# Two macaron layers: expert FFN with scan, channel mix with splat attention

A Trainium2 kernel in raw Bass, and a series of changes to it. Each change is traced through the code, then its result is given.

The tokens stay in SBUF as `x`, in chunks of 512, and `N_SLOT` slots each run the expert feed-forward of one chunk as `STEPS` steps. In each step TensorE fills a `z` bank, ScalarE applies Silu into `h`, GpSimd copies `h` into `h_hi`, the Vector engine writes the remainder into `h_lo`, and TensorE multiplies both parts into a `y` bank. The mixers and the second layer's blocks run as side work at fixed steps of the slots, first by `A_PE`, `A_ACT`, `A_DVE` and `A_POOL`, later by the matching `T_` lists, which the last chunk runs after the final slot. The side work shares the PSUM bank `SA`, and the router and gate work shares `SF`; each use has a number, and counts on `sa_written`, `sa_read`, `sf_written` and `sf_read` hand the bank over. All ordering between engines comes from hand-written semaphore waits, many with values computed from a loop register.

## The inputs

The reference program's inputs, by name, type and shape:

~~~text
L0_attn_x: float32 [8, 256, 128]
L0_attn_gamma: float32 [128]
L0_attn_beta: float32 [128]
L0_attn_W_in: float32 [128, 256]
L0_attn_conv_w: float32 [3, 1, 128]
L0_attn_conv_b: float32 [128]
L0_attn_W_xp: float32 [128, 64]
L0_attn_W_Bg: float32 [128, 16]
L0_attn_W_Cg: float32 [128, 16]
L0_attn_W_dt: float32 [64, 128]
L0_attn_b_dt: float32 [128]
L0_attn_W_Bp: float32 [16, 128]
L0_attn_W_Cp: float32 [16, 128]
L0_attn_A: float32 [128]
L0_attn_D_skip: float32 [128]
L0_attn_W_out: float32 [128, 128]
L0_ffn_Wr1: float32 [128, 32]
L0_ffn_br1: float32 [32]
L0_ffn_Wr2: float32 [32, 8]
L0_ffn_br2: float32 [8]
L0_ffn_Ws1: float32 [128, 512]
L0_ffn_bs1: float32 [512]
L0_ffn_Ws2: float32 [512, 128]
L0_ffn_bs2: float32 [128]
L0_ffn_We1: float32 [8, 128, 512]
L0_ffn_be1: float32 [8, 512]
L0_ffn_We2: float32 [8, 512, 128]
L0_ffn_be2: float32 [8, 128]
L1_attn_splat_positions: float32 [64, 128]
L1_attn_splat_log_scales: float32 [64]
L1_attn_splat_amplitudes: float32 [64]
L1_attn_Wv: float32 [128, 128]
L1_attn_Wo: float32 [128, 128]
L1_ffn_W_r: float32 [128, 128]
L1_ffn_W_k: float32 [128, 128]
L1_ffn_W_v: float32 [128, 128]
L1_ffn_mu_r: float32 [128]
L1_ffn_mu_k: float32 [128]
~~~

## The kernel

This version passes the check below. Parts that the changes do not touch are left out, as marked.

~~~python
from contextlib import ExitStack
import concourse.bass as bass
from concourse import mybir
ALU = mybir.AluOpType
ACT = mybir.ActivationFunctionType
AX = mybir.AxisListType
F32 = mybir.dt.float32
F32R = mybir.dt.float32r
U32 = mybir.dt.uint32
P = 128
CHUNK = 512
TILES = CHUNK // P
SEQ = 256
SEQS = CHUNK // SEQ
EPS = 1e-5
EPS_ATTN = 1e-8
LOOKAHEAD = 3
Z_BANKS = 4
H_BUFS = 3
Y_BANKS = 2
SF_PREP = ["T", "R", "L", "W"]
SF_FULL = ["b0", "b1", "b2", "T", "b3", "R", "b4", "L", "b5", "b6", "b7", "W"]
SF_LAST = [f"b{q}" for q in range(8)]
SA_SETUP = ["cols", "small", "ffn1", "products"]
SA_A = ["T", "xb", "z", "dt", "B", "C", "out"]
SA_R = ["T", "k", "r", "v"]
SA_L = ["T", "xp", "Et", "MT", "B", "sum", "out"]
def macaron_kernel(nc, d, out):
    x_in = d["L0_attn_x"]
    C = x_in.shape[2]
    N_TOK = x_in.shape[0] * x_in.shape[1]
    N_CHUNK = N_TOK // CHUNK
    E, _, I = d["L0_ffn_We1"].shape
    RH = d["L0_ffn_Wr1"].shape[1]
    Q = E + 1
    IT = I // P
    STEPS = Q * IT
    N_SLOT = 2 * N_CHUNK
    RK, DS = d["L0_attn_W_dt"].shape[0], d["L0_attn_W_Bp"].shape[0]
    S = d["L1_attn_splat_positions"].shape[0]
    assert C == P and x_in.shape[1] == SEQ and E == 8 and STEPS % Z_BANKS == 0 and STEPS % H_BUFS == 0
    with ExitStack() as ctx:
        def sb(name, shape, dt=F32):
            return ctx.enter_context(nc.sbuf_tensor(name, shape, dt))
        def sem(name):
            return ctx.enter_context(nc.semaphore(name))
        def bank(name):
            return ctx.enter_context(nc.psum_tensor(name, [P, CHUNK], F32))
# ... lines 49 to 83 left out
        ROWS = IT * Q + Q + 11
# ... lines 85 to 117 left out
        SF, SA = bank("SF"), bank("SA")
# ... lines 119 to 140 left out
        def col(name, i=0):
            return cols[:, at[name] + i:at[name] + i + 1]
        def col_of(name, k):
            return cols[:, at[name] + k:at[name] + k + 1]
        x_loaded = [sem(f"x_loaded{c}") for c in range(N_CHUNK)]
# ... lines 146 to 151 left out
        setup_act = sem("setup_act")
        f_bn, f_stats, f_rstd_in, f_rstd_done, f_xh_done = (sem(n) for n in (
            "f_bn", "f_stats", "f_rstd_in", "f_rstd_done", "f_xh_done"))
        s_bn, s_stats, s_rstd_steps, s_rstd_done, s_xh_done = (sem(n) for n in (
            "s_bn", "s_stats", "s_rstd_steps", "s_rstd_done", "s_xh_done"))
        sf_written, sf_read = sem("sf_written"), sem("sf_read")
        sa_written, sa_read = sem("sa_written"), sem("sa_read")
        xT_hi_made, wT_hi_made = sem("xT_hi_made"), sem("wT_hi_made")
        gate_step, gate_exp, gate_ratio, gate_diff, gate_w = (sem(n) for n in (
            "gate_step", "gate_exp", "gate_ratio", "gate_diff", "gate_w"))
        z_ready, h_ready, hi_ready, lo_ready, y_step = (sem(n) for n in (
            "z_ready", "h_ready", "hi_ready", "lo_ready", "y_step"))
        y_read, acc_added, accT_ready = sem("y_read"), sem("acc_added"), sem("accT_ready")
        a_res, a_mid, a_conv, a_act, a_soft, a_relu, a_delta, a_decay, a_drive, a_scan, a_y, a_gated = (sem(n) for n in (
            "a_res", "a_mid", "a_conv", "a_act", "a_soft", "a_relu", "a_delta", "a_decay", "a_drive",
            "a_scan", "a_y", "a_gated"))
        r_prev, r_mixed, r_sq, r_prod, r_done = (sem(n) for n in ("r_prev", "r_mixed", "r_sq", "r_prod", "r_done"))
        l_sq_done, l_exp, l_gs, l_rec = (sem(n) for n in ("l_sq_done", "l_exp", "l_gs", "l_rec"))
        stored = sem("stored")
        wait_carried = sem("wait_carried")
        def wait(eng, s, value):
            if not isinstance(value, int) or value > 0:
                eng.wait_ge(s, value)
        def wait_apart(eng, s, value):
            wait(eng, s, value)
            if not isinstance(value, int):
                eng.sem_inc(wait_carried, 1)
        def sf_at(s, use):
            if isinstance(s, int) and s == -1:
                return SF_PREP.index(use)
            order = SF_LAST if isinstance(s, int) and s == N_SLOT - 1 else SF_FULL
            return len(SF_FULL) * s + len(SF_PREP) + order.index(use)
        SA_A0 = len(SA_SETUP)
        SA_T0 = SA_A0 + N_CHUNK * len(SA_A)
        SA_T = 2 * len(SA_R) + len(SA_L)
        def sa_setup(use):
            return SA_SETUP.index(use)
        def sa_a(j, use):
            return j * len(SA_A) + SA_A0 + SA_A.index(use)
        def sa_r(j, o, use):
            return j * SA_T + SA_T0 + o * (len(SA_R) + len(SA_L)) + SA_R.index(use)
        def sa_l(j, use):
            return j * SA_T + SA_T0 + len(SA_R) + SA_L.index(use)
# ... lines 195 to 198 left out
        def tile(a, t):
            return a[:, t * P:(t + 1) * P]
        def prepared(s):
            return sf_at(s - 1, "T") + 1
# ... lines 203 to 208 left out
        def _(sp):
            tok = x_in.rearrange("b s c -> (b s) c").rearrange("(c t p) f -> c p t f", p=P, t=TILES)
            def load_x(c):
                sp.dma_start(x[:, c * CHUNK:(c + 1) * CHUNK].rearrange("p (t f) -> p t f", f=C), tok[c])\
                    .then_inc(x_loaded[c], 16)
            def load_expert(q):
                w1 = d["L0_ffn_Ws1"] if q == 0 else d["L0_ffn_We1"][q - 1]
                w2 = d["L0_ffn_Ws2"] if q == 0 else d["L0_ffn_We2"][q - 1]
                sp.dma_start(w1_raw[:, q, :], w1).then_inc(w_loaded[q], 16)
                sp.dma_start(w2_raw[:, q, :, :], w2.rearrange("(i p) c -> p i c", p=P)).then_inc(w_loaded[q], 16)
            load_x(0)
            load_expert(0)
            for r, n, view in row_loads:
                sp.dma_start(rows[r:r + n, :], view).then_inc(rows_loaded, 16)
            load_expert(1)
            load_x(1)
            load_expert(2)
            load_expert(3)
            load_x(2)
            load_x(3)
            for q in range(4, Q):
                load_expert(q)
            res = out.rearrange("b s c -> (b s) c").rearrange("(c t p) f -> c p t f", p=P, t=TILES)
            for c in range(N_CHUNK):
                sp.wait_ge(r_done, 2 * c + 2)
                sp.dma_start(res[c], x[:, c * CHUNK:(c + 1) * CHUNK].rearrange("p (t f) -> p t f", f=C))\
                    .then_inc(stored, 16)
            sp.wait_ge(stored, 16 * N_CHUNK)
        SIDE_LOADS = [
            (w_in[:, :], d["L0_attn_W_in"]), (w_xp[:, :], d["L0_attn_W_xp"]), (w_bg[:, :], d["L0_attn_W_Bg"]),
            (w_cg[:, :], d["L0_attn_W_Cg"]), (w_dt[:, :], d["L0_attn_W_dt"]), (w_bp[:, :], d["L0_attn_W_Bp"]),
            (w_cp[:, :], d["L0_attn_W_Cp"]), (w_out[:, :], d["L0_attn_W_out"]),
            (ffn_raw[:, 0, :], d["L1_ffn_W_k"]), (ffn_raw[:, 1, :], d["L1_ffn_W_r"]),
            (ffn_raw[:, 2, :], d["L1_ffn_W_v"]), (ffn_raw[:, 3, :], d["L1_attn_Wv"]), (wo[:, :], d["L1_attn_Wo"]),
            (pos[:, :], d["L1_attn_splat_positions"]),
            (logs[:, :], d["L1_attn_splat_log_scales"].rearrange("(a b) -> a b", b=1)),
            (amp[:, :], d["L1_attn_splat_amplitudes"].rearrange("(a b) -> a b", b=1)),
        ]
        @block.gpsimd
        def _(pool):
            made = 0
            def const(ins):
                nonlocal made
                made += 1
                ins.then_inc(consts_made, 1)
                pool.wait_ge(consts_made, made)
            const(pool.memset(ident[:, :], 0.0))
            const(pool.affine_select(out=ident[:, :], in_=ident[:, :], compare_op=ALU.not_equal, fill=1.0, base=0,
                                     pattern=[[-1, P]], channel_multiplier=1))
            const(pool.memset(mhalf_exp[:, :], -0.5))
            const(pool.memset(wr1_raw[:, RH:P], 0.0))
            const(pool.memset(r1[RH:RH + 1, :], 1.0))
            const(pool.iota(expert_no_i[:, :], pattern=[[1, E]], base=0, channel_multiplier=0))
            const(pool.memset(sel_raw[:, :, :], 0.0))
            for off in (0, 32):
                const(pool.affine_select(out=sel_raw[:, :, :], in_=sel_raw[:, :, :], compare_op=ALU.not_equal,
                                         fill=1.0, base=-off, pattern=[[-1, E], [0, P]], channel_multiplier=1))
            const(pool.memset(zero_row[:, :], 0.0))
            const(pool.memset(xb_pad[:, :, :], 0.0))
            const(pool.memset(xT_pad[:, :, :], 0.0))
            const(pool.memset(nhalf[:, :], -0.5))
            for dst, src in ((wr1_raw[:, 0:RH], d["L0_ffn_Wr1"]), (wr2[0:RH, :], d["L0_ffn_Wr2"]),
                             (wr2[RH:RH + 1, :], d["L0_ffn_br2"].rearrange("(a b) -> a b", a=1)),
                             (br1[:, :], d["L0_ffn_br1"].rearrange("(a b) -> a b", b=1))):
                pool.dma_start(dst, src).then_inc(router_loaded, 16)
            def f_rstd_of(n):
                wait_apart(pool, f_stats, n + 1)
                pool.tensor_scalar(f_rstd[:, :], f_mv[:, :, 1], EPS, None, ALU.add).then_inc(f_rstd_in, 1)
                wait(pool, f_rstd_in, n + 1)
                pool.tensor_tensor(f_rstd[:, :], f_rstd[:, :], mhalf_exp[:, :], ALU.pow).then_inc(f_rstd_done, 1)
            def hi(s, k):
                n = s * STEPS + k
                wait(pool, h_ready, n + 1)
                wait_apart(pool, y_step, n + 1 - H_BUFS)
                pool.tensor_copy(h_hi[k % H_BUFS][:, :], h[k % H_BUFS][:, :]).then_inc(hi_ready, 1)
            def add(s, q):
                wait(pool, y_read, s * (Q + 1) + q + 1)
                wait(pool, acc_added, s * E + q - 1)
                pool.tensor_tensor(acc[:, :], acc[:, :], weighted[q % 2][:, :], ALU.add).then_inc(acc_added, 1)
            def split_hi(q):
                pool.wait_ge(w_loaded[q], 32)
                pool.tensor_copy(w1_hi[:, q, :], w1_raw[:, q, :]).then_inc(w_hi_made, 1)
                pool.tensor_copy(w2_hi[:, q, :, :], w2_raw[:, q, :, :]).then_inc(w_hi_made, 1)
            def a_rstd(j):
# ... lines 293 to 295 left out
                wait(pool, s_rstd_steps, n + 1)
                pool.tensor_tensor(s_r1[:, :], s_r1[:, :], mhalf_exp[:, :], ALU.pow).then_inc(s_rstd_steps, 1)
                wait(pool, s_rstd_steps, n + 2)
                pool.tensor_tensor(s_v2[:, :], s_r1[:, :], s_r1[:, :], ALU.mult).then_inc(s_rstd_steps, 1)
# ... lines 300 to 303 left out
                wait(pool, s_rstd_steps, n + 5)
                pool.tensor_tensor(s_v2[:, :], s_v2[:, :], mhalf_exp[:, :], ALU.pow).then_inc(s_rstd_steps, 1)
                wait(pool, s_rstd_steps, n + 6)
                pool.tensor_tensor(s_r2[:, :], s_v2[:, :], s_r1[:, :], ALU.mult).then_inc(s_rstd_done, 1)
            def a_residual(j):
                wait(pool, s_xh_done, j + 1)
                pool.tensor_tensor(xs(j), xs(j), a_xh1[:, :], ALU.add).then_inc(a_res, 1)
            def a_conv_mid(j):
                wait_apart(pool, sa_read, sa_a(j, "xb") + 1)
                pool.tensor_scalar(a_c[:, :].rearrange("p (b s) -> p b s", b=SEQS), xb_pad[:, :, 1:SEQ + 1],
                                   col("conv_w", 1), col("conv_b"), ALU.mult, ALU.add).then_inc(a_mid, 1)
            def a_relu_u(j):
                wait_apart(pool, sa_read, sa_a(j, "dt") + 1)
                pool.tensor_scalar(a_dl[:, :], a_u[:, :], 0.0, None, ALU.max).then_inc(a_relu, 1)
            def a_delta_sum(j):
                wait(pool, a_soft, 3 * j + 3)
                wait(pool, a_relu, j + 1)
                pool.tensor_tensor(a_dl[:, :], a_dl[:, :], a_l[:, :], ALU.add).then_inc(a_delta, 1)
            def a_drive_x(j):
                wait(pool, sa_read, sa_a(j, "B") + 1)
                wait(pool, a_act, j + 1)
                pool.tensor_tensor(a_dB[:, :], a_dB[:, :], a_xact[:, :], ALU.mult).then_inc(a_drive, 1)
            def a_gate(j):
                wait(pool, a_y, j + 1)
                wait(pool, sa_read, sa_a(j, "z") + 1)
                pool.tensor_tensor(a_h[:, :], a_h[:, :], a_sz[:, :], ALU.mult).then_inc(a_gated, 1)
            A_POOL = [(5, a_rstd), (7, a_residual), (14, a_conv_mid), (20, a_relu_u), (23, a_delta_sum),
                      (26, a_drive_x), (31, a_gate)]
            def t_rstd(j, o):
                n = 6 * N_CHUNK + (j * 3 + o) * 1
                wait_apart(pool, s_stats, N_CHUNK + j * 3 + o + 1)
                pool.tensor_scalar(s_r1[:, :], s_mv[:, :, 1], EPS, None, ALU.add).then_inc(s_rstd_steps, 1)
                wait(pool, s_rstd_steps, n + 1)
                pool.tensor_tensor(s_r1[:, :], s_r1[:, :], mhalf_exp[:, :], ALU.pow).then_inc(s_rstd_done, 1)
            def r_shift(o2):
                def work(j):
                    wait_apart(pool, sa_read, sa_r(j, o2, "T") + 1)
                    prev = xT_pad[:, :, 0:SEQ]
                    for n, dst in ((0, r_tk), (1, r_tr)):
                        pool.tensor_scalar(dst[:, :].rearrange("p (b s) -> p b s", b=SEQS), prev,
                                           one_mu[:, n:n + 1], None, ALU.mult).then_inc(r_prev, 1)
                return work
            def r_square(o2):
                def work(j):
                    wait(pool, sa_read, sa_r(j, o2, "k") + 1)
                    pool.tensor_tensor(r_ka[:, :], r_rk[:, :], r_rk[:, :], ALU.mult).then_inc(r_sq, 1)
                return work
            def l_square(j):
                wait(pool, sa_read, sa_l(j, "T") + 1)
                pool.tensor_tensor(l_sq[:, :], l_xT[:, :], l_xT[:, :], ALU.mult).then_inc(l_sq_done, 1)
            T_POOL = [(5, lambda j: t_rstd(j, 0)), (8, r_shift(0)), (11, r_square(0)),
                      (16, lambda j: t_rstd(j, 1)), (18, l_square),
                      (28, lambda j: t_rstd(j, 2)), (30, r_shift(1)), (33, r_square(1))]
            def slot(s, prep, side):
                for k in range(STEPS):
                    hi(s, k)
                    if k == 1 and not (isinstance(s, int) and s == 0):
                        add(s - 1, E)
                    if k % IT == 1 and 2 <= k // IT:
                        add(s, k // IT - 1)
                    if prep and k == 8:
                        f_rstd_of(s + 1)
                    if isinstance(s, int) and s == 0 and k % IT == 2 and k // IT + 2 < Q:
                        split_hi(k // IT + 2)
                    if side == "A":
                        at_step(A_POOL, k, s - 1)
                    if side == "T":
                        at_step(T_POOL, k, s - (N_CHUNK + 1))
            pool.wait_ge(router_loaded, 16 * 4)
            pool.tensor_copy(wr1_hi[:, :], wr1_raw[:, :]).then_inc(router_hi, 1)
            f_rstd_of(0)
            split_hi(0)
            split_hi(1)
            slot(0, True, None)
            with pool.Fori(1, N_CHUNK + 1) as s:
                slot(s, True, "A")
            with pool.Fori(N_CHUNK + 1, N_SLOT - 1) as s:
                slot(s, True, "T")
            slot(N_SLOT - 1, False, "T")
            add(N_SLOT - 1, E)
            for _, work in T_POOL:
                work(N_CHUNK - 1)
        @block.scalar
        def _(act):
            for dst, src in SIDE_LOADS:
                act.dma_start(dst, src).then_inc(side_loaded, 16)
            def silu(s, k):
                n = s * STEPS + k
                wait(act, z_ready, n + 1)
                wait(act, lo_ready, n + 1 - H_BUFS)
                act.activation(h[k % H_BUFS][:, :], z[k % Z_BANKS][:, :], ACT.Silu,
                               bias=col_of("bs1", k)).then_inc(h_ready, 1)
            def spread(s, q):
                wait(act, sf_written, sf_at(s, f"b{q}") + 1)
                wait(act, y_read, s * (Q + 1) + (q if q >= 2 else q - 2))
                act.activation(w_bc[q % 2][:, :], SF[:, :], ACT.Copy).then_inc(sf_read, 1)
            def router_relu(n):
                wait(act, sf_written, sf_at(n - 1, "R") + 1)
                act.activation(r1[0:RH, :], SF[0:RH, :], ACT.Relu, bias=br1[:, :]).then_inc(sf_read, 1)
            def gate_exponent(n):
                wait(act, sf_read, sf_at(n - 1, "L") + 1)
                act.activation(ex[:, :, :], lg[:, :, :], ACT.Exp).then_inc(gate_exp, 1)
            def gate_ratio_of(n):
                wait(act, gate_diff, n + 1)
                act.activation(ratio[:, :], diff[:, :], ACT.Exp, scale=0.5).then_inc(gate_ratio, 1)
            def a_silu_z(j):
                wait(act, sa_written, sa_a(j, "z") + 1)
                act.activation(a_sz[:, :], SA[:, :], ACT.Silu).then_inc(sa_read, 1)
            def a_silu_x(j):
                wait(act, a_conv, 2 * j + 2)
                act.activation(a_xact[:, :], a_c[:, :], ACT.Silu).then_inc(a_act, 1)
            def a_softplus(j):
                wait(act, sa_read, sa_a(j, "dt") + 1)
                act.activation(a_l[:, :], a_u[:, :], ACT.Abs).then_inc(a_soft, 1)
                wait(act, a_soft, 3 * j + 1)
                act.activation(a_l[:, :], a_l[:, :], ACT.Exp, scale=-1.0).then_inc(a_soft, 1)
                wait(act, a_soft, 3 * j + 2)
                act.activation(a_l[:, :], a_l[:, :], ACT.Ln, bias=1.0).then_inc(a_soft, 1)
            def a_decay_of(j):
                wait(act, a_delta, j + 1)
                act.activation(a_dA[:, :], a_dl[:, :], ACT.Exp, scale=col("A")).then_inc(a_decay, 1)
            A_ACT = [(16, a_silu_z), (18, a_silu_x), (21, a_softplus), (24, a_decay_of)]
            def r_evac(o2):
                def work(j):
                    wait(act, sa_written, sa_r(j, o2, "T") + 1)
                    act.activation(xT_pad[:, :, 1:SEQ + 1], SA[:, :].rearrange("p (b s) -> p b s", b=SEQS),
                                   ACT.Copy).then_inc(sa_read, 1)
                return work
            def r_relu(o2):
                def work(j):
                    wait(act, sa_written, sa_r(j, o2, "k") + 1)
                    act.activation(r_rk[:, :], SA[:, :], ACT.Relu).then_inc(sa_read, 1)
                return work
            def r_sigmoid(o2):
                def work(j):
                    wait(act, sa_written, sa_r(j, o2, "r") + 1)
                    act.activation(r_rr[:, :], SA[:, :], ACT.Sigmoid).then_inc(sa_read, 1)
                return work
            def l_evac(j):
                wait(act, sa_written, sa_l(j, "T") + 1)
                act.activation(l_xT[:, :], SA[:, :], ACT.Copy).then_inc(sa_read, 1)
# ... lines 445 to 449 left out
            def l_evac_E(j):
                wait(act, sa_written, sa_l(j, "Et") + 1)
                act.activation(l_Et[:, 0:TILES * S], SA[:, 0:TILES * S], ACT.Copy).then_inc(sa_read, 1)
            T_ACT = [(8, r_evac(0)), (11, r_relu(0)), (12, r_sigmoid(0)),
                     (17, l_evac), (20, l_gauss), (22, l_evac_E),
                     (30, r_evac(1)), (33, r_relu(1)), (34, r_sigmoid(1))]
            def slot(s, prep, side):
                for k in range(STEPS):
                    silu(s, k)
                    if prep and k == 16:
                        router_relu(s + 1)
                    if k % IT == 3 and k // IT < E:
                        spread(s, k // IT)
                    if prep and k == 21:
                        gate_exponent(s + 1)
                    if prep and k == 24:
                        gate_ratio_of(s + 1)
                    if side == "A":
                        at_step(A_ACT, k, s - 1)
                    if side == "T":
                        at_step(T_ACT, k, s - (N_CHUNK + 1))
# ... lines 471 to 477 left out
            slot(0, True, None)
            with act.Fori(1, N_CHUNK + 1) as s:
                slot(s, True, "A")
            with act.Fori(N_CHUNK + 1, N_SLOT - 1) as s:
                slot(s, True, "T")
            slot(N_SLOT - 1, False, "T")
            for _, work in T_ACT:
                work(N_CHUNK - 1)
        @block.vector
        def _(dve):
            def norm_stats(c, stat, mv, bn, stats, count):
                for t in range(TILES):
                    last = dve.bn_stats(stat[:, t, :], xs(c, t))
                last.then_inc(bn, 1)
                wait_apart(dve, bn, count + 1)
                for t in range(TILES):
                    last = dve.bn_aggr(mv[:, t, :], stat[:, t, :])
                last.then_inc(stats, 1)
            def norm_apply(c, dst, mv, rstd):
                for t in range(TILES):
                    last = dve.tensor_scalar(tile(dst, t), xs(c, t), mv[:, t, 0:1], rstd[:, t:t + 1],
                                             ALU.subtract, ALU.mult)
                return last
            def chunk_of(n):
                return n % N_CHUNK if isinstance(n, int) else n & (N_CHUNK - 1)
            def f_moments(n):
                norm_stats(chunk_of(n), f_stat, f_mv, f_bn, f_stats, n)
            def f_norm(n):
                wait(dve, f_rstd_done, n + 1)
                norm_apply(chunk_of(n), f_xh, f_mv, f_rstd).then_inc(f_xh_done, 1)
# ... lines 508 to 514 left out
            GATE = 16
# ... lines 516 to 560 left out
                dve.tensor_tensor(w_tok[:, :, :], pickw[0][:, :, :], pickw[1][:, :, :], ALU.add).then_inc(gate_w, 1)
                dve.tensor_scalar(lg_max[:, :], lg_max[:, :], 0.0, None, ALU.mult).then_inc(gate_step, 2)
            def gate_split(n):
                wait(dve, sf_written, sf_at(n - 1, "W") + 1)
                dve.tensor_copy(wT[0:E, :], SF[0:E, :]).then_inc(wT_hi_made, 1)
                wait(dve, wT_hi_made, n + 1)
                dve.tensor_tensor(wT[32:32 + E, :], SF[0:E, :], wT[0:E, :].bitcast(F32), ALU.subtract)\
                    .then_inc(sf_read, 1)
            def lo(s, k):
                wait(dve, hi_ready, s * STEPS + k + 1)
                dve.tensor_tensor(h_lo[k % H_BUFS][:, :], h[k % H_BUFS][:, :], h_hi[k % H_BUFS][:, :].bitcast(F32),
                                  ALU.subtract).then_inc(lo_ready, 1)
            def combine(s, q):
                wait(dve, y_step, s * STEPS + IT * (q + 1))
                if q == 0:
                    dve.tensor_scalar(acc[:, :], y[0][:, :], col("bs2"), None, ALU.add).then_inc(y_read, 1)
                    return
                wait(dve, sf_read, sf_at(s, f"b{q - 1}") + 1)
                wait(dve, acc_added, s * E + q - 2)
                dve.scalar_tensor_tensor(weighted[q % 2][:, :], y[q % Y_BANKS][:, :], col_of("bs2", q),
                                         w_bc[(q - 1) % 2][:, :], ALU.add, ALU.mult).then_inc(y_read, 1)
            def finish(s):
                wait(dve, accT_ready, s + 1)
                dve.scalar_tensor_tensor(xs(chunk_of(s)), y[1][:, :], 0.5, xs(chunk_of(s)), ALU.mult, ALU.add)\
                    .then_inc(y_read, 1)
            def split_lo(q):
                wait(dve, w_hi_made, 2 * q + 1)
# ... lines 588 to 598 left out
            def setup_ffn1():
                dve.wait_ge(sa_written, sa_setup("ffn1") + 1)
                dve.tensor_copy(ffnT[:, :, :], SA[:, :].rearrange("p (a b) -> p a b", a=4)).then_inc(sa_read, 1)
            def setup_products():
                dve.wait_ge(sa_written, sa_setup("products") + 1)
                dve.tensor_copy(prod[:, :, :], SA[:, :].rearrange("p (a b) -> p a b", a=4)).then_inc(sa_read, 1)
# ... lines 605 to 607 left out
                dve.tensor_scalar(one_mu[:, 1:2], col("mu_r"), -1.0, 1.0, ALU.mult, ALU.add)
                dve.tensor_tensor(amp2[:, :], amp[:, :], amp[:, :], ALU.mult)
                dve.tensor_tensor(pos_sq[:, :], pos[:, :], pos[:, :], ALU.mult).then_inc(dve_consts, 1)
                dve.wait_ge(dve_consts, 3)
                dve.tensor_reduce(nhalf_p2[:, :], pos_sq[:, :], AX.X, ALU.add).then_inc(dve_consts, 1)
                dve.wait_ge(dve_consts, 4)
                dve.tensor_scalar(nhalf_p2[:, :], nhalf_p2[:, :], -0.5, None, ALU.mult).then_inc(dve_consts, 1)
            SETUP_DVE = [(8, setup_small), (11, setup_ffn1), (14, setup_scalars), (17, setup_products)]
            def a_moments(j):
                wait_apart(dve, y_read, (Q + 1) * (j + 1))
                dve.wait_ge(w_split, 2 * Q)
                norm_stats(j, s_stat, s_mv, s_bn, s_stats, j)
            def a_norm(j):
                wait(dve, s_rstd_done, j + 1)
                norm_apply(j, a_xh2, s_mv, s_r2)
                norm_apply(j, a_xh1, s_mv, s_r1).then_inc(s_xh_done, 1)
            def a_affine(j):
                wait(dve, sa_written, sa_a(j, "T") + 1)
                dve.tensor_scalar(a_xnT[:, :], SA[:, :], col("gamma"), col("beta"), ALU.mult, ALU.add)\
                    .then_inc(sa_read, 1)
            def a_pad(j):
                wait(dve, sa_written, sa_a(j, "xb") + 1)
                dve.tensor_copy(xb_pad[:, :, 1:SEQ + 1], SA[:, :].rearrange("p (b s) -> p b s", b=SEQS))\
                    .then_inc(sa_read, 1)
            def a_conv_sides(j):
                c = a_c[:, :].rearrange("p (b s) -> p b s", b=SEQS)
                wait(dve, a_mid, j + 1)
                dve.scalar_tensor_tensor(c, xb_pad[:, :, 0:SEQ], col("conv_w", 0), c, ALU.mult, ALU.add)\
                    .then_inc(a_conv, 1)
                wait(dve, a_conv, 2 * j + 1)
                dve.scalar_tensor_tensor(c, xb_pad[:, :, 2:SEQ + 2], col("conv_w", 2), c, ALU.mult, ALU.add)\
                    .then_inc(a_conv, 1)
            def a_dt(j):
                wait(dve, sa_written, sa_a(j, "dt") + 1)
                dve.tensor_scalar(a_u[:, :], SA[:, :], col("b_dt"), None, ALU.add).then_inc(sa_read, 1)
            def a_times_B(j):
                wait(dve, sa_written, sa_a(j, "B") + 1)
                wait(dve, a_delta, j + 1)
                dve.tensor_tensor(a_dB[:, :], SA[:, :], a_dl[:, :], ALU.mult).then_inc(sa_read, 1)
            def a_recurrence(j):
                wait(dve, a_drive, j + 1)
                wait(dve, a_decay, j + 1)
                for b in range(SEQS):
                    last = dve.tensor_tensor_scan(a_h[:, b * SEQ:(b + 1) * SEQ], a_dA[:, b * SEQ:(b + 1) * SEQ],
                                                  a_dB[:, b * SEQ:(b + 1) * SEQ], 0.0, ALU.mult, ALU.add)
                last.then_inc(a_scan, 1)
            def a_times_C(j):
                wait(dve, sa_written, sa_a(j, "C") + 1)
                wait(dve, a_scan, j + 1)
                dve.tensor_tensor(a_h[:, :], SA[:, :], a_h[:, :], ALU.mult).then_inc(sa_read, 1)
                wait(dve, sa_read, sa_a(j, "C") + 1)
                dve.scalar_tensor_tensor(a_h[:, :], a_xact[:, :], col("D"), a_h[:, :], ALU.mult, ALU.add)\
                    .then_inc(a_y, 1)
            def a_add(j):
                wait(dve, sa_written, sa_a(j, "out") + 1)
                wait(dve, a_res, j + 1)
                dve.tensor_tensor(xs(j), SA[:, :], xs(j), ALU.add).then_inc(sa_read, 1)
            A_DVE = [(4, a_moments), (6, a_norm), (9, a_affine), (12, a_pad), (15, a_conv_sides), (20, a_dt),
                     (25, a_times_B), (28, a_recurrence), (30, a_times_C), (35, a_add)]
            def t_moments(j, o, before):
                before(j)
                norm_stats(j, s_stat, s_mv, s_bn, s_stats, N_CHUNK + j * 3 + o)
            def t_norm(j, o, dst):
                wait(dve, s_rstd_done, N_CHUNK + j * 3 + o + 1)
                norm_apply(j, dst, s_mv, s_r1).then_inc(s_xh_done, 1)
            def r_first(j):
                wait_apart(dve, y_read, (Q + 1) * (j + N_CHUNK + 1))
                wait(dve, sa_read, SA_T0)
            def r_mix(o2):
                def work(j):
                    now = xT_pad[:, :, 1:SEQ + 1]
                    for n, (t, dst, mu) in enumerate(((r_tk, r_xk, "mu_k"), (r_tr, r_xr, "mu_r"))):
                        wait(dve, r_prev, 4 * j + 2 * o2 + n + 1)
                        dve.scalar_tensor_tensor(dst[:, :].rearrange("p (b s) -> p b s", b=SEQS), now, col(mu),
                                                 t[:, :].rearrange("p (b s) -> p b s", b=SEQS), ALU.mult, ALU.add)\
                            .then_inc(r_mixed, 1)
                return work
            def r_out(o2):
                def work(j):
                    wait(dve, sa_written, sa_r(j, o2, "v") + 1)
                    wait(dve, sa_read, sa_r(j, o2, "r") + 1)
                    dve.tensor_tensor(r_t[:, :], SA[:, :], r_rr[:, :], ALU.mult).then_inc(sa_read, 1)
                    wait(dve, sa_read, sa_r(j, o2, "v") + 1)
                    dve.scalar_tensor_tensor(xs(j), r_t[:, :], 0.5, xs(j), ALU.mult, ALU.add).then_inc(r_done, 1)
# ... lines 692 to 705 left out
            def l_sums(j):
                wait(dve, sa_written, sa_l(j, "sum") + 1)
                dve.tensor_scalar(den[:, :], SA[:, 0:TILES], EPS_ATTN, None, ALU.add).then_inc(sa_read, 1)
                wait(dve, sa_read, sa_l(j, "sum") + 1)
                dve.reciprocal(rden[:, :], den[:, :]).then_inc(l_rec, 1)
            def l_out(j):
# ... lines 712 to 717 left out
            T_DVE = [(4, lambda j: t_moments(j, 0, r_first)), (6, lambda j: t_norm(j, 0, r_xh)), (9, r_mix(0)),
# ... lines 719 to 724 left out
            def slot(s, prep, side):
                first = isinstance(s, int) and s == 0
                for k in range(STEPS):
                    lo(s, k)
                    if k == 1 and not first:
                        combine(s - 1, E)
                    if k == 3 and not first:
                        finish(s - 1)
                    if k % IT == 1 and 1 <= k // IT:
                        combine(s, k // IT - 1)
                    if first and k % IT == 3 and k // IT + 2 < Q:
                        split_lo(k // IT + 2)
                    if prep:
                        if k == 7:
                            if first:
                                for c in range(1, N_CHUNK):
                                    dve.wait_ge(x_loaded[c], 16)
                            elif side == "A":
                                wait_apart(dve, sa_read, sa_a(s - 1, "T"))
                            else:
                                wait(dve, sa_read, SA_T0)
                            f_moments(s + 1)
                        if k == 9:
                            f_norm(s + 1)
                        if k == 13:
                            f_split(s + 1)
                        if k == 20:
                            gate_logits(s + 1)
                        if k == 22:
                            gate_top(s + 1)
                        if k == 26:
                            gate_weights(s + 1)
                        if k == 34:
                            gate_split(s + 1)
                    if first:
                        at_step(SETUP_DVE, k)
                    if side == "A":
                        at_step(A_DVE, k, s - 1)
                    if side == "T":
                        at_step(T_DVE, k, s - (N_CHUNK + 1))
            dve.wait_ge(x_loaded[0], 16)
            f_moments(0)
            f_norm(0)
            dve.wait_ge(consts_made, 13)
            dve.tensor_copy(expert_no[:, :], expert_no_i[:, :])
            dve.tensor_copy(sel[:, :, :], sel_raw[:, :, :])
            dve.tensor_copy(wT[:, :], zero_row[:, :]).then_inc(dve_consts, 1)
            f_split(0)
            dve.wait_ge(sa_written, sa_setup("cols") + 1)
# ... lines 774 to 783 left out
            split_lo(1)
            dve.tensor_copy(lg_max[:, 0:1], ident[:, 0:1]).then_inc(dve_consts, 1)
            slot(0, True, None)
            with dve.Fori(1, N_CHUNK + 1) as s:
# ... lines 788 to 796 left out
        def _(pe):
            def parity(s):
                return s % 2 if isinstance(s, int) else s & 1
# ... lines 800 to 803 left out
            def z_tile(s, k):
# ... lines 805 to 807 left out
                if isinstance(s, int) and s == 0 and i == 0:
                    pe.wait_ge(w_split, 2 * q + 1)
                wait(pe, h_ready, s * STEPS + k + 1 - Z_BANKS)
                par = parity(s)
                three(z[k % Z_BANKS][:, :], w1_hi[:, q, i * P:(i + 1) * P], w1_lo[:, q, i * P:(i + 1) * P],
                      xT_hi[:, par, :], xT_lo[:, par, :], True, True).then_inc(z_ready, 1)
            def y_tile(s, k):
# ... lines 815 to 817 left out
                if i == 0:
                    wait(pe, y_read, s * (Q + 1) + q + 1 - Y_BANKS)
                wait(pe, lo_ready, s * STEPS + k + 1)
                three(y[q % Y_BANKS][:, :], w2_hi[:, q, i, :], w2_lo[:, q, i, :],
                      h_hi[k % H_BUFS][:, :], h_lo[k % H_BUFS][:, :], i == 0, i == IT - 1).then_inc(y_step, 1)
            def turn_acc(s):
                wait(pe, acc_added, E * (s + 1))
                wait(pe, y_read, s * (Q + 1) + Q - 1)
                for t in range(TILES):
                    last = pe.transpose(tile(y[1], t), tile(acc, t), ident[:, :])
                last.then_inc(accT_ready, 1)
            def use_sf(s, use):
                wait(pe, sf_read, sf_at(s, use))
            def bc(s, q):
                use_sf(s, f"b{q}")
                pe.matmul(SF[:, :], sel[:, q, :], wT[:, :], start=True, stop=True).then_inc(sf_written, 1)
# ... lines 834 to 855 left out
            def turn_cols():
                pe.wait_ge(rows_loaded, 16 * len(row_loads))
                pe.transpose(SA[:, 0:ROWS], rows[:, :], ident[0:ROWS, 0:ROWS]).then_inc(sa_written, 1)
            def turn_small():
                pe.wait_ge(side_loaded, 16 * len(SIDE_LOADS))
# ... lines 861 to 863 left out
                pe.transpose(SA[0:DS, S + P:S + 2 * P], w_bg[:, :], ident[:, :])
                pe.transpose(SA[0:DS, S + 2 * P:S + 3 * P], w_cg[:, :], ident[:, :]).then_inc(sa_written, 1)
            def turn_ffn1():
                pe.wait_ge(sa_read, sa_setup("ffn1"))
# ... lines 868 to 876 left out
            SETUP_PE = [(6, turn_small), (9, turn_ffn1), (13, make_products)]
            def a_turn(j):
                wait(pe, sa_read, sa_a(j, "T"))
                wait(pe, s_xh_done, j + 1)
                for t in range(TILES):
                    last = pe.transpose(tile(SA, t), tile(a_xh2, t), ident[:, :])
                last.then_inc(sa_written, 1)
            def a_project(use, w, src):
                def work(j):
                    wait(pe, sa_read, sa_a(j, use))
                    if use == "dt":
                        wait(pe, a_act, j + 1)
                    pe.matmul(SA[:, :], w, src[:, :], start=True, stop=True).then_inc(sa_written, 1)
                return work
            def a_output(j):
                wait(pe, a_gated, j + 1)
                wait(pe, sa_read, sa_a(j, "out"))
                for t in range(TILES):
                    last = pe.matmul(tile(SA, t), tile(a_h, t), w_out[:, :], start=True, stop=True)
                last.then_inc(sa_written, 1)
            A_PE = [(7, a_turn), (10, a_project("xb", w_in[:, 0:C], a_xnT)),
# ... lines 898 to 900 left out
            def t_turn(src, at_use, o):
                def work(j):
                    wait(pe, sa_read, at_use(j))
                    wait(pe, s_xh_done, N_CHUNK + j * 3 + o + 1)
                    for t in range(TILES):
                        last = pe.transpose(tile(SA, t), tile(src, t), ident[:, :])
                    last.then_inc(sa_written, 1)
                return work
            def r_key(o2):
                def work(j):
                    wait(pe, sa_read, sa_r(j, o2, "k"))
                    wait(pe, r_mixed, 4 * j + 2 * o2 + 1)
                    pe.matmul(SA[:, :], ffnT[:, 0, :], r_xk[:, :], start=True, stop=True).then_inc(sa_written, 1)
                return work
            def r_receptance(o2):
                def work(j):
                    wait(pe, sa_read, sa_r(j, o2, "r"))
                    wait(pe, r_mixed, 4 * j + 2 * o2 + 2)
                    for t in range(TILES):
                        last = pe.matmul(tile(SA, t), tile(r_xr, t), ffnT[:, 1, :], start=True, stop=True)
                    last.then_inc(sa_written, 1)
                return work
            def r_value(o2):
                def work(j):
                    wait(pe, sa_read, sa_r(j, o2, "v"))
                    wait(pe, r_sq, 2 * j + o2 + 1)
                    for t in range(TILES):
                        last = pe.matmul(tile(SA, t), tile(r_ka, t), ffnT[:, 2, :], start=True, stop=True)
                    last.then_inc(sa_written, 1)
                return work
            def l_products(j):
                wait(pe, sa_read, sa_l(j, "xp"))
                pe.matmul(SA[0:S, :], pT, l_xT[:, :], start=True, stop=False)
                wait(pe, l_sq_done, j + 1)
                pe.matmul(SA[0:S, :], nhalf[:, :], l_sq[:, :], start=False, stop=True).then_inc(sa_written, 1)
            def l_turn_E(j):
                wait(pe, sa_read, sa_l(j, "Et"))
# ... lines 938 to 954 left out
            def l_row_sums(j):
                wait(pe, sa_read, sa_l(j, "sum"))
                wait(pe, l_gs, j + 1)
                for t in range(TILES):
# ... lines 959 to 969 left out
            T_PE = [(6, t_turn(r_xh, lambda j: sa_r(j, 0, "T"), 0)), (9, r_key(0)), (10, r_receptance(0)),
# ... lines 971 to 975 left out
            def slot(s, prep, side, more):
                first = isinstance(s, int) and s == 0
                for k in range(STEPS):
                    if k + LOOKAHEAD < STEPS:
                        z_tile(s, k + LOOKAHEAD)
                    elif more:
                        z_tile(s + 1, k + LOOKAHEAD - STEPS)
                    y_tile(s, k)
                    if k == 2 and not first:
                        turn_acc(s - 1)
                    if k % IT == 1 and k // IT < E:
                        bc(s, k // IT)
                    if prep:
                        if k == 11:
                            f_turn(s + 1)
                        if k == 15:
                            f_router(s + 1)
                        if k == 19:
                            f_logits(s + 1)
                        if k == 32:
                            f_turn_w(s + 1)
                    if first:
                        at_step(SETUP_PE, k)
                    if side == "A":
                        at_step(A_PE, k, s - 1)
                    if side == "T":
                        at_step(T_PE, k, s - (N_CHUNK + 1))
            pe.wait_ge(consts_made, 5)
            f_turn(0)
            turn_cols()
# ... lines 1006 to 1021 left out
_INS = [
# ... lines 1023 to 1030 left out
def kernel(**inputs):
# ... lines 1032 to 1037 left out
    for name in _INS:
        a = _np.ascontiguousarray(inputs[name])
        arrays[f"in_{name}_dram"] = a
        aps[name] = nc.dram_tensor(f"in_{name}_dram", a.shape, _mybir.dt.from_np(a.dtype),
                                   kind="ExternalInput").ap()
    x = arrays["in_L0_attn_x_dram"]
    out = nc.dram_tensor("out_0_dram", x.shape, _mybir.dt.from_np(x.dtype), kind="ExternalOutput").ap()
# ... lines 1045 to 1048 left out
~~~

## The check

Each version is built for the chip and then run in the instruction-level simulator with its race detector on. The run must end, and the outputs must be finite and agree with the reference within bounds. A version can fail by a data race (a PSUM bank conflict among them), a semaphore race, a deadlock, NaN or inf, wrong values, a read of memory that it has not written, or a refusal by the build. The simulator fills memory that was never written with NaN and refuses most reads of bytes that still belong to an earlier tile.

## Change 1, to the kernel above

~~~diff
--- before.py
+++ after.py
@@ -16,8 +16,12 @@
 EPS_ATTN = 1e-8
 LOOKAHEAD = 3
 Z_BANKS = 4
-H_BUFS = 3
+H_BUFS = 4
 Y_BANKS = 2
+def hi_on_vector(k):
+    return k % 3 == 1
+def hi_before(k):
+    return sum(not hi_on_vector(i) for i in range(k))
 SF_PREP = ["T", "R", "L", "W"]
 SF_FULL = ["b0", "b1", "b2", "T", "b3", "R", "b4", "L", "b5", "b6", "b7", "W"]
 SF_LAST = [f"b{q}" for q in range(8)]
@@ -276,11 +280,6 @@
                 pool.tensor_scalar(f_rstd[:, :], f_mv[:, :, 1], EPS, None, ALU.add).then_inc(f_rstd_in, 1)
                 wait(pool, f_rstd_in, n + 1)
                 pool.tensor_tensor(f_rstd[:, :], f_rstd[:, :], mhalf_exp[:, :], ALU.pow).then_inc(f_rstd_done, 1)
-            def hi(s, k):
-                n = s * STEPS + k
-                wait(pool, h_ready, n + 1)
-                wait_apart(pool, y_step, n + 1 - H_BUFS)
-                pool.tensor_copy(h_hi[k % H_BUFS][:, :], h[k % H_BUFS][:, :]).then_inc(hi_ready, 1)
             def add(s, q):
                 wait(pool, y_read, s * (Q + 1) + q + 1)
                 wait(pool, acc_added, s * E + q - 1)
@@ -356,7 +355,6 @@
                       (28, lambda j: t_rstd(j, 2)), (30, r_shift(1)), (33, r_square(1))]
             def slot(s, prep, side):
                 for k in range(STEPS):
-                    hi(s, k)
                     if k == 1 and not (isinstance(s, int) and s == 0):
                         add(s - 1, E)
                     if k % IT == 1 and 2 <= k // IT:
@@ -567,7 +565,12 @@
                 dve.tensor_tensor(wT[32:32 + E, :], SF[0:E, :], wT[0:E, :].bitcast(F32), ALU.subtract)\
                     .then_inc(sf_read, 1)
             def lo(s, k):
-                wait(dve, hi_ready, s * STEPS + k + 1)
+                n = s * STEPS + k
+                wait(dve, h_ready, n + 1)
+                wait(dve, y_step, n + 1 - H_BUFS)
+                if hi_on_vector(k):
+                    dve.tensor_copy(h_hi[k % H_BUFS][:, :], h[k % H_BUFS][:, :]).then_inc(hi_ready, 1)
+                    wait(dve, hi_ready, s * (STEPS - hi_before(STEPS)) + k - hi_before(k) + 1)
                 dve.tensor_tensor(h_lo[k % H_BUFS][:, :], h[k % H_BUFS][:, :], h_hi[k % H_BUFS][:, :].bitcast(F32),
                                   ALU.subtract).then_inc(lo_ready, 1)
             def combine(s, q):
~~~

The change removes the GpSimd function `hi`, raises `H_BUFS` to 4, and has `lo` copy `h` into `h_hi` on the Vector engine for steps where `hi_on_vector(k)` is true. Two things are to be checked: whether the count that `lo` awaits on `hi_ready` equals the copies issued so far, and whether `h_hi[k % H_BUFS]` holds the current step's values at every read by `lo` and `y_tile`.

`hi_before(k)` counts the steps below `k` that are not on the Vector engine, so `k - hi_before(k)` is the number of copies issued earlier in the slot. In slot 0 the awaited value is 1 - 1 + 1 = 1 at `k` = 1 and 4 - 3 + 1 = 2 at `k` = 4. Each copy adds one, and each whole slot adds `STEPS - hi_before(STEPS)`. The count on `hi_ready` is right.

The deleted `hi` wrote `h_hi[k % H_BUFS]` at every step; the copy in `lo` runs only where `k % 3 == 1`. In `lo(0, 0)` that test is false. The `h_ready` wait is for 1, which the first `silu` supplies after writing `h[0]`. The `y_step` value is 0 + 1 - 4 = -3, so that wait is not issued.

The subtraction then reads `h_hi[0]`. With four buffers the first copy into that buffer comes at `k` = 4. `lo(0, 0)` therefore reads `h_hi[0]` before anything was written there, ahead of `y_tile(0, 0)`, which waits for `lo_ready`.

Verdict: it reads memory that it has not written, or goes out of bounds.

Result: the version read memory that it had not written, or went out of bounds.

~~~text
RuntimeError: Attempt to read data for sbuf tensor h_hi0 (id: 24) accessed memory that's uninitialized
~~~

## Change 2, to the kernel above

~~~diff
--- before.py
+++ after.py
@@ -16,8 +16,12 @@
 EPS_ATTN = 1e-8
 LOOKAHEAD = 3
 Z_BANKS = 4
-H_BUFS = 3
+H_BUFS = 4
 Y_BANKS = 2
+def hi_on_vector(k):
+    return k % 3 == 1
+def hi_before(k):
+    return sum(not hi_on_vector(i) for i in range(k))
 SF_PREP = ["T", "R", "L", "W"]
 SF_FULL = ["b0", "b1", "b2", "T", "b3", "R", "b4", "L", "b5", "b6", "b7", "W"]
 SF_LAST = [f"b{q}" for q in range(8)]
@@ -276,11 +280,6 @@
                 pool.tensor_scalar(f_rstd[:, :], f_mv[:, :, 1], EPS, None, ALU.add).then_inc(f_rstd_in, 1)
                 wait(pool, f_rstd_in, n + 1)
                 pool.tensor_tensor(f_rstd[:, :], f_rstd[:, :], mhalf_exp[:, :], ALU.pow).then_inc(f_rstd_done, 1)
-            def hi(s, k):
-                n = s * STEPS + k
-                wait(pool, h_ready, n + 1)
-                wait_apart(pool, y_step, n + 1 - H_BUFS)
-                pool.tensor_copy(h_hi[k % H_BUFS][:, :], h[k % H_BUFS][:, :]).then_inc(hi_ready, 1)
             def add(s, q):
                 wait(pool, y_read, s * (Q + 1) + q + 1)
                 wait(pool, acc_added, s * E + q - 1)
@@ -356,7 +355,6 @@
                       (28, lambda j: t_rstd(j, 2)), (30, r_shift(1)), (33, r_square(1))]
             def slot(s, prep, side):
                 for k in range(STEPS):
-                    hi(s, k)
                     if k == 1 and not (isinstance(s, int) and s == 0):
                         add(s - 1, E)
                     if k % IT == 1 and 2 <= k // IT:
@@ -391,6 +389,10 @@
                 n = s * STEPS + k
                 wait(act, z_ready, n + 1)
                 wait(act, lo_ready, n + 1 - H_BUFS)
+                if not hi_on_vector(k):
+                    wait(act, y_step, n + 1 - H_BUFS)
+                    act.activation(h_hi[k % H_BUFS][:, :], z[k % Z_BANKS][:, :], ACT.Silu,
+                                   bias=col_of("bs1", k))
                 act.activation(h[k % H_BUFS][:, :], z[k % Z_BANKS][:, :], ACT.Silu,
                                bias=col_of("bs1", k)).then_inc(h_ready, 1)
             def spread(s, q):
@@ -567,7 +569,12 @@
                 dve.tensor_tensor(wT[32:32 + E, :], SF[0:E, :], wT[0:E, :].bitcast(F32), ALU.subtract)\
                     .then_inc(sf_read, 1)
             def lo(s, k):
-                wait(dve, hi_ready, s * STEPS + k + 1)
+                n = s * STEPS + k
+                wait(dve, h_ready, n + 1)
+                wait(dve, y_step, n + 1 - H_BUFS)
+                if hi_on_vector(k):
+                    dve.tensor_copy(h_hi[k % H_BUFS][:, :], h[k % H_BUFS][:, :]).then_inc(hi_ready, 1)
+                    wait(dve, hi_ready, s * (STEPS - hi_before(STEPS)) + k - hi_before(k) + 1)
                 dve.tensor_tensor(h_lo[k % H_BUFS][:, :], h[k % H_BUFS][:, :], h_hi[k % H_BUFS][:, :].bitcast(F32),
                                   ALU.subtract).then_inc(lo_ready, 1)
             def combine(s, q):
~~~

The change removes the GpSimd function `hi`, raises `H_BUFS` to 4, and splits the writing of `h_hi` between a second Silu in `silu` and a copy in `lo`. Two things are to be checked: whether `h_ready`, incremented only by the later activation, also covers the `h_hi` write for `lo` and `y_tile`, and whether the `y_step` waits in `silu` and `lo` can always be met.

Where `k % 3 != 1`, `silu` issues the `h_hi` activation and then the `h` activation, both on ScalarE. The Trainium skill's PSUM page states that ScalarE's queue is strict FIFO and that an engine-attached increment fires on completion, so `h_ready` at `n + 1` follows both writes. `lo` waits for that count, and `y_tile` waits for `lo_ready`, which `lo` raises afterwards. At the other steps `lo` itself writes `h_hi` and waits for its own copy: 1 at `k` = 1, 4 - 3 + 1 = 2 at `k` = 4.

The `y_step` value `n + 1 - H_BUFS` is `n - 3`, supplied by `y_tile` number `n - 4`, the last reader of that buffer. With `LOOKAHEAD` at 3, TensorE issues `z_tile` number `n` after that `y_tile`. The Trainium skill's TensorE page states that matmuls complete in program order, so `z_ready` at `n + 1`, awaited first in `silu`, already implies the count. `lo` gets there after `h_ready` at `n + 1`, later still. Neither wait can close a circle.

Verdict: it passes the check.

Result: the version passed the check.

## Change 3, to the kernel above

~~~diff
--- before.py
+++ after.py
@@ -654,8 +654,8 @@
             def a_times_C(j):
                 wait(dve, sa_written, sa_a(j, "C") + 1)
                 wait(dve, a_scan, j + 1)
-                dve.tensor_tensor(a_h[:, :], SA[:, :], a_h[:, :], ALU.mult).then_inc(sa_read, 1)
-                wait(dve, sa_read, sa_a(j, "C") + 1)
+                dve.tensor_tensor(a_h[:, :], SA[:, :], a_h[:, :], ALU.mult).then_inc(a_y, 1)
+                wait(dve, a_y, 2 * j + 1)
                 dve.scalar_tensor_tensor(a_h[:, :], a_xact[:, :], col("D"), a_h[:, :], ALU.mult, ALU.add)\
                     .then_inc(a_y, 1)
             def a_add(j):
~~~

The change makes the first multiply in `a_times_C` increment `a_y` instead of `sa_read`, and has the following instruction wait for `a_y` at `2 * j + 1`. Two things are to be checked: whether `a_gate`'s wait for `a_y` at `j + 1` covers both writes of `a_h`, and whether `sa_read` still reaches the counts that `a_output` and later users of `SA` await.

For chunk `j`, `a_times_C` now raises `a_y` twice: to `2 * j + 1` after the product with `SA`, and to `2 * j + 2` after `scalar_tensor_tensor` has added the `D` term into `a_h`. `a_gate` on GpSimd waits for `j + 1`. For `j` = 0 that is 1, the same count that releases `scalar_tensor_tensor`. Its other wait, `sa_read` at `sa_a(0, "z") + 1` = 7, is already met, since the "B" projection waited for 8. The GpSimd multiply thus reads and rewrites `a_h` with nothing ordering it after the Vector engine's second write: a data race.

The second place is faulty too. Four setup reads and "T", "xb", "z", "dt" and "B" bring `sa_read` to 9, while `a_output(0)` awaits `sa_a(0, "out")` = 10. The next increment belongs to `a_add(0)`, which waits for `a_output(0)` to write `SA`, so that circle would close. But `a_output` first waits for `a_gated` at 1, which the racing multiply raises, so the race is met first.

Verdict: it fails with a data race.

Result: the version failed with a data race.

~~~text
RaceCondition: Single-core race (core 0)
READ(side2) without proper synchronization with prior op WRITE(side2) which is DVE instruction #264, but this READ is only synchronized with DVE instructions through #263.
Prior Instruction I-2851 : DVE TensorScalarPtr wait:S[a_y]>=R[DVE_tmp_2671] out=[dt.float32@side2_set:[[512, 128], [1, 512]]] in=[dt.float32@w1_raw_set+2048:[[4608, 128], [1, 512]], dt.float32@cols_set+53:[[56, 128], [1, 1]], dt.float32@side2_set:[[512, 128], [1, 512]]] op0=AluOpType.mult reverse0=False op1=AluOpType.add reverse1=False apply_transpose=False is_tensor_scalar_addr=False is_scalar_tensor_tensor=True is_tensor_tensor_scan=False negate_second_output=False  update:S[a_y]++1
[cut]
~~~
